# A change to a kernel

A Trainium2 kernel in Tile for eight cores. Each change is traced through the code before it is run; then its result is given, and at the end why.

## The inputs

From the reference program:

~~~python
kernel_name = 'mk_macaron_d1_jaxref_r8_d34b66'
~~~

The reference program's inputs, by name, type and shape, before any split over the cores:

~~~text
L0_attn_hidden_states: bfloat16 [1, 2048, 512]
L0_attn_Wq: bfloat16 [4096, 512]
L0_attn_Wk: bfloat16 [1024, 512]
L0_attn_Wv: bfloat16 [1024, 512]
L0_attn_Wo: bfloat16 [512, 4096]
L0_attn_Wg: bfloat16 [4096, 512]
L0_attn_Win: bfloat16 [32, 512]
L0_attn_dt_bias: bfloat16 [32]
L0_attn_A_log_bias: bfloat16 [32]
L0_attn_gnorm_w: bfloat16 [128]
L0_ffn_router_weight: bfloat16 [64, 512]
L0_ffn_router_bias: bfloat16 [64]
L0_ffn_expert_bias: bfloat16 [64, 512]
~~~

## The kernel

This version passes the check below.

~~~python
import numpy as np
import ml_dtypes
import concourse.bass as bass
import concourse.tile as tile
from concourse import mybir
BF = mybir.dt.bfloat16
F32 = mybir.dt.float32
ACT = mybir.ActivationFunctionType
ALU = mybir.AluOpType
PSUM = bass.MemoryType.PSUM
DRAM = bass.MemoryType.DRAM
GROUPS = [list(range(8))]
CORES = ("core_a", "core_b", "hbm")
P = 128
HID = 512
L = 2048
NCH = 16
NH = 4
def input_shard_spec():
    return {
        "L0_attn_Wq": (CORES, None),
        "L0_attn_Wk": (CORES, None),
        "L0_attn_Wv": (CORES, None),
        "L0_attn_Wg": (CORES, None),
        "L0_attn_Win": (CORES, None),
        "L0_attn_dt_bias": (CORES,),
        "L0_attn_A_log_bias": (CORES,),
        "L0_attn_Wo": (None, CORES),
    }
def _tables():
    inv = 1.0 / 10000.0 ** (np.arange(0, P, 2, dtype=np.float32) / P)
    ang = np.arange(L, dtype=np.float32)[None, :] * inv.astype(np.float32)[:, None]
    cos = np.concatenate([np.cos(ang), np.cos(ang)], 0)
    sin = np.concatenate([-np.sin(ang), np.sin(ang)], 0)
    idx = np.arange(P)
    b16 = lambda a: np.ascontiguousarray(a.astype(ml_dtypes.bfloat16))
    sel = np.zeros((P, 8, P), np.float32)
    for n in range(8):
        for s in range(8):
            for t in range(16):
                sel[s * 16 + t, n, n * 16 + t] = 1.0
    return dict(
        cs=b16(np.stack([cos, sin], 1)),
        ident=b16(np.eye(P)),
        ident32=np.eye(P, dtype=np.float32),
        ones=b16(np.full((P, P), 1.0 / P)),
        sel=b16(sel),
        tri=(idx[:, None] <= idx[None, :]).astype(np.float32),
        one32=np.ones((P, P), np.float32),
        mask=np.where(idx[None, :] >= idx[:, None], 0.0, -1e30).astype(np.float32),
    )
def kernel(tc: tile.TileContext, ins: dict, outs: list) -> None:
    from contextlib import ExitStack
    nc = tc.nc
    out = outs[0]
    x_d = ins["L0_attn_hidden_states"]
    with ExitStack() as es:
        const = es.enter_context(tc.tile_pool(name="const", bufs=1))
        big = es.enter_context(tc.tile_pool(name="big", bufs=1))
        work = es.enter_context(tc.tile_pool(name="work", bufs=2))
        small = es.enter_context(tc.tile_pool(name="small", bufs=4))
        psum = es.enter_context(tc.tile_pool(name="psum", bufs=1, space=PSUM))
        dram = es.enter_context(tc.tile_pool(name="dram", bufs=1, space=DRAM))
        def pst(tag, bufs, shape=(P, 512), dt=F32):
            return psum.tile(list(shape), dt, name="ps_" + tag, tag=tag, bufs=bufs)
        nc.scalar.preload_act_table_set("natural_log_exp_and_others")
        pid = nc.sync.partition_id()
        xv = x_d.rearrange("o (a n r t) h -> (o r) a n t h", a=2, n=8, r=8, t=16)
        xb = []
        for a in range(2):
            t = big.tile([P, HID], BF, name=f"xb{a}")
            nc.sync.dma_start(
                out=t[:],
                in_=xv[bass.ds(pid, 1), a].rearrange("o n t h -> (o n) t h"),
            )
            xb.append(t)
        tab = _tables()
        def load_const(name, dt):
            arr = tab[name]
            d = nc.inline_tensor(arr, name=f"c_{name}")
            t = const.tile(list(arr.shape), dt, name=name)
            nc.gpsimd.dma_start(out=t[:], in_=d[:])
            return t
        ident = load_const("ident", BF)
        rw = const.tile([64, HID], BF, name="rw")
        nc.sync.dma_start(out=rw[:], in_=ins["L0_ffn_router_weight"][:, :])
        eb = const.tile([64, HID], BF, name="eb")
        nc.sync.dma_start(out=eb[:], in_=ins["L0_ffn_expert_bias"][:, :])
        rb = const.tile([1, 64], BF, name="rb")
        nc.sync.dma_start(out=rb[:], in_=ins["L0_ffn_router_bias"][:].unsqueeze(0))
        onesrow = const.tile([1, P], BF, name="onesrow")
        nc.vector.memset(onesrow[:], 1.0)
        eps = const.tile([P, 1], F32, name="eps")
        nc.vector.memset(eps[:], 1e-5)
        def load_w(key, rows):
            nt = rows // P
            tag = {"Wq": "ktok", "Wg": "vtok", "Wo": "gate"}.get(key, "raw_" + key)
            t = big.tile([P, nt, HID], BF, name="raw_" + key, tag=tag, bufs=4 if tag == "gate" else 1)
            nc.sync.dma_start(
                out=t[:], in_=ins["L0_attn_" + key].rearrange("(a p) h -> p a h", p=P)
            )
            return t
        win = const.tile([NH, HID], BF, name="raw_Win")
        nc.sync.dma_start(out=win[:], in_=ins["L0_attn_Win"][:, :])
        wv = load_w("Wv", 128)
        wk = load_w("Wk", 128)
        wg = load_w("Wg", 512)
        wq = load_w("Wq", 512)
        wo = load_w("Wo", 512)
        dtb = const.tile([P, NH], BF, name="dtb")
        nc.sync.dma_start(out=dtb[:], in_=ins["L0_attn_dt_bias"][:].partition_broadcast(P))
        alog = const.tile([P, NH], BF, name="alog")
        nc.sync.dma_start(
            out=alog[:], in_=ins["L0_attn_A_log_bias"][:].partition_broadcast(P)
        )
        gw = const.tile([P, 1], BF, name="gw")
        nc.sync.dma_start(out=gw[:], in_=ins["L0_attn_gnorm_w"][:].unsqueeze(1))
        tri = load_const("tri", F32)
        one32 = load_const("one32", F32)
        ident32 = load_const("ident32", F32)
        mask = load_const("mask", F32)
        ones = load_const("ones", BF)
        cs_t = load_const("cs", BF)
        sel = load_const("sel", BF)
        rwT = const.tile([P, 4, 64], BF, name="rwT")
        pt = pst("proj", 2, (P, 4, 64), BF)
        for kt in range(4):
            nc.tensor.transpose(pt[:, kt, :], rw[:, kt * P : (kt + 1) * P], ident[:64, :64])
        nc.vector.tensor_copy(rwT[:], pt[:])
        def ln_stats(src, nm):
            st = small.tile([P, 6], F32, name="st", tag="st")
            nc.vector.bn_stats(st[:], src)
            mv = small.tile([P, 2], F32, name="mv", tag="mv")
            nc.vector.bn_aggr(mv[:], st[:])
            rs = small.tile([P, 1], F32, name="rs", tag="rs")
            nc.scalar.activation(rs[:], mv[:, 1:2], ACT.Ln, bias=eps[:])
            nc.scalar.activation(rs[:], rs[:], ACT.Exp, scale=-0.5)
            return mv, rs
        def normed_T(src, mv, rs, dst):
            h = work.tile([P, HID], BF, name="h", tag="h")
            nc.vector.tensor_scalar(
                h[:], src, mv[:, 0:1], rs[:], op0=ALU.subtract, op1=ALU.mult
            )
            p = pst("proj", 2, (P, 4, P), BF)
            for kt in range(4):
                nc.tensor.transpose(p[:, kt, :], h[:, kt * P : (kt + 1) * P], ident[:])
            nc.vector.tensor_copy(dst, p[:])
        def ffn(src, dst):
            for _ in ffn_steps(src, dst):
                pass
        def ffn_steps(src, dst):
            mv, rs = ln_stats(src, "f")
            yield
            hT = work.tile([P, 4, P], BF, name="hT", tag="hT")
            normed_T(src, mv, rs, hT[:])
            pl = pst("proj", 2, (P, 64))
            for kt in range(4):
                nc.tensor.matmul(pl[:], hT[:, kt, :], rwT[:, kt, :], start=kt == 0, stop=False)
            nc.tensor.matmul(pl[:], onesrow[:], rb[:], start=False, stop=True)
            m8 = small.tile([P, 8], F32, name="m8", tag="m8")
            nc.vector.max(m8[:], pl[:])
            nm = small.tile([P, 1], F32, name="nm", tag="nm")
            nc.vector.tensor_scalar(nm[:], m8[:, 0:1], -1.0, None, op0=ALU.mult)
            ex = small.tile([P, 64], F32, name="ex", tag="ex")
            z = small.tile([P, 1], F32, name="z", tag="z")
            nc.scalar.activation(ex[:], pl[:], ACT.Exp, bias=nm[:], accum_out=z[:])
            yield
            w = small.tile([P, 64], BF, name="w", tag="w")
            ws = small.tile([P, 1], F32, name="ws", tag="ws")
            nc.vector.scalar_tensor_tensor(
                w[:], pl[:], m8[:, 7:8], ex[:], op0=ALU.is_ge, op1=ALU.mult, accum_out=ws[:]
            )
            pw = pst("proj", 2, (64, P), BF)
            nc.tensor.transpose(pw[:], w[:], ident[:])
            wT = small.tile([64, P], BF, name="wT", tag="wT")
            nc.vector.tensor_copy(wT[:], pw[:])
            pm = pst("proj", 2)
            nc.tensor.matmul(pm[:], wT[:], eb[:], start=True, stop=True)
            s2 = small.tile([P, 1], F32, name="s2", tag="s2")
            nc.vector.tensor_scalar(z[:], z[:], 2.0, None, op0=ALU.mult)
            nc.vector.reciprocal(s2[:], z[:])
            u = small.tile([P, 1], F32, name="u", tag="u")
            nc.vector.scalar_tensor_tensor(
                u[:], ws[:], s2[:], rs[:], op0=ALU.mult, op1=ALU.mult
            )
            c = small.tile([P, 1], F32, name="c", tag="c")
            nc.vector.tensor_scalar(c[:], mv[:, 0:1], u[:], -1.0, op0=ALU.mult, op1=ALU.mult)
            nc.vector.tensor_scalar(u[:], u[:], 1.0, None, op0=ALU.add)
            t = work.tile([P, HID], F32, name="t", tag="fft", bufs=1)
            nc.vector.tensor_scalar(t[:], src, u[:], c[:], op0=ALU.mult, op1=ALU.add)
            nc.vector.scalar_tensor_tensor(
                dst, pm[:], s2[:], t[:], op0=ALU.mult, op1=ALU.add
            )
        def exchange(cc, k, dst, src, pattern, repeat):
            kw = dict(repeat=pattern) if repeat else dict(rearrange=pattern)
            inc = cc.remote_dma_broadcast_einops(dst, src, remote_sem=cc.sems[k], **kw)
            cc.wait_inc(cc.sems[k], inc, acquire=[dst])
        x1 = []
        every = []
        evs = [big.tile([P, 8, 4, P], BF, name=f"ev{a}", tag=f"ev{a}") for a in range(2)]
        cc1 = es.enter_context(ExitStack())
        ccg = cc1.enter_context(
            tc.collective(replica_groups=GROUPS, shared_outs=[e[:] for e in evs], sems=2)
        )
        for a in range(2):
            t = big.tile([P, HID], F32, name=f"x1_{a}")
            ffn(xb[a][:], t[:])
            x1.append(t)
            mv, rs = ln_stats(t[:], "n")
            hn = work.tile([P, 4, P], BF, name="hn", tag="hn")
            normed_T(t[:], mv, rs, hn[:])
            ev = evs[a]
            exchange(ccg, a, ev[:], hn[:], "R p k f -> S p R k f", True)
            hc = big.tile([P, 4, 8, P], BF, name=f"hc{a}")
            for kt in range(4):
                nc.vector.tensor_copy(
                    hc[:, kt].rearrange("p n (r t) -> p n r t", r=8),
                    ev[:, :, kt, :].rearrange("p r (n t) -> p n r t", n=8),
                )
            every.append(hc)
        cc1.close()
        recv = [big.tile([P, 8, HID], BF, name=f"recv{a}") for a in range(2)]
        fin = [big.tile([P, 8, HID], BF, name=f"fin{a}", tag=f"ev{a}") for a in range(2)]
        cc = es.enter_context(
            tc.collective(
                replica_groups=GROUPS,
                shared_outs=[t[:] for t in recv + fin],
                sems=10,
            )
        )
        def wT4(dst, srcs, scale=None):
            p = pst("proj", 2, (P, 4, P), BF)
            for i, s in enumerate(srcs):
                nc.tensor.transpose(p[:, i, :], s, ident[:])
            if scale is None:
                nc.scalar.copy(dst, p[:])
            else:
                nc.vector.tensor_scalar(dst, p[:], scale, None, op0=ALU.mult)
        sl = lambda i: slice(i * P, (i + 1) * P)
        wvT = const.tile([P, 4, 132], BF, name="wvT")
        wT4(wvT[:, :, 0:P], [wv[:, 0, sl(k)] for k in range(4)])
        pw_ = pst("proj", 2, (P, 4, NH), BF)
        for kt in range(4):
            nc.tensor.transpose(pw_[:, kt, :], win[:, sl(kt)], ident[:NH, :NH])
        nc.vector.tensor_copy(wvT[:, :, P : P + NH], pw_[:])
        wkT = const.tile([P, 4, P], BF, name="wkT")
        wT4(wkT[:], [wk[:, 0, sl(k)] for k in range(4)])
        wgT = const.tile([P, NH, 4, P], BF, name="wgT")
        wqT = const.tile([P, NH, 4, P], BF, name="wqT")
        woT = const.tile([P, NH, HID], BF, name="woT")
        for h in range(NH):
            wT4(wgT[:, h], [wg[:, h, sl(k)] for k in range(4)])
        for h in range(NH):
            wT4(wqT[:, h], [wq[:, h, sl(k)] for k in range(4)])
        gw32 = const.tile([P, 1], F32, name="gw32")
        nc.vector.tensor_copy(gw32[:], gw[:])
        for h in range(NH):
            wT4(
                woT[:, h, :].rearrange("p (a b) -> p a b", a=4),
                [wo[:, k, sl(h)] for k in range(4)],
                gw32[:],
            )
        nA = const.tile([P, NH], F32, name="nA")
        nc.scalar.activation(nA[:], alog[:], ACT.Exp)
        nc.vector.tensor_scalar(nA[:], nA[:], -1.0, None, op0=ALU.mult)
        gate, qT, qe, vw, dec = {}, {}, {}, {}, {}
        ktok = big.tile([P, NCH, P], BF, name="ktok", tag="ktok")
        vtok = big.tile([P, NCH, P], BF, name="vtok", tag="vtok")
        bcol = big.tile([P, NCH, NH], F32, name="bcol")
        cdec = big.tile([P, NCH, NH], F32, name="cdec")
        wcol = big.tile([P, NCH, NH], F32, name="wcol")
        def grp(g, kt):
            n0 = (g % 2) * 4
            return every[g // 2][:, kt, n0 : n0 + 4, :]
        def v_dt(half):
            ev = every[half]
            zt = small.tile([P, 8, NH], F32, name="zt", tag="zt", bufs=2)
            for n2 in range(4):
                p = pst("proj", 2, (P, 2, 256))
                for j in range(2):
                    n = n2 * 2 + j
                    for kt in range(4):
                        nc.tensor.matmul(
                            p[:, j, 0:132],
                            ev[:, kt, n, :],
                            wvT[:, kt, :],
                            start=kt == 0,
                            stop=kt == 3,
                        )
                c0 = half * 8 + n2 * 2
                nc.scalar.copy(vtok[:, c0 : c0 + 2, :], p[:, :, 0:P])
                nc.vector.tensor_tensor(
                    zt[:, n2 * 2 : n2 * 2 + 2, :],
                    p[:, :, P : P + NH],
                    dtb[:].unsqueeze(1).broadcast_to([P, 2, NH]),
                    op=ALU.add,
                )
            yield
            s32 = lambda nm: small.tile([P, 8, NH], F32, name=nm, tag=nm, bufs=2)
            na = s32("na")
            nc.vector.scalar_tensor_tensor(
                na[:], zt[:], -1.0, zt[:], op0=ALU.mult, op1=ALU.min
            )
            nc.scalar.activation(na[:], na[:], ACT.Exp)
            nc.scalar.activation(na[:], na[:], ACT.Ln, bias=1.0)
            dt = s32("dt")
            nc.vector.scalar_tensor_tensor(
                dt[:], zt[:], 0.0, na[:], op0=ALU.max, op1=ALU.add
            )
            g = s32("g")
            nc.vector.tensor_tensor(
                g[:], dt[:], nA[:].unsqueeze(1).broadcast_to([P, 8, NH]), op=ALU.mult
            )
            pg = pst("proj", 2, (P, 2, 32))
            gf = g[:].rearrange("p a b -> p (a b)")
            nc.tensor.matmul(pg[:, 0, :], tri[:], gf, start=True, stop=True)
            nc.tensor.matmul(pg[:, 1, :], one32[:], gf, start=True, stop=True)
            G = s32("G")
            Gf = G[:].rearrange("p a b -> p (a b)")
            nc.vector.tensor_copy(Gf, pg[:, 0, :])
            hs = slice(half * 8, half * 8 + 8)
            nc.scalar.activation(
                cdec[:, hs, :].rearrange("p a b -> p (a b)"), pg[:, 1, :], ACT.Exp
            )
            nc.vector.tensor_scalar(dt[:], dt[:], 1e-18, None, op0=ALU.max)
            nc.scalar.activation(dt[:], dt[:], ACT.Ln)
            nc.vector.tensor_tensor(bcol[:, hs, :], dt[:], G[:], op=ALU.subtract)
            wl = s32("wl")
            nc.vector.tensor_tensor(
                wl[:].rearrange("p a b -> p (a b)"),
                pg[:, 1, :],
                bcol[:, hs, :].rearrange("p a b -> p (a b)"),
                op=ALU.add,
            )
            nc.scalar.activation(wcol[:, hs, :], wl[:], ACT.Exp)
            pr = pst("proj", 2, (32, P))
            nc.tensor.transpose(pr[:], Gf, ident32[:])
            grow = small.tile([32, P], F32, name="grow", tag="grow", bufs=2)
            nc.vector.tensor_copy(grow[:], pr[:])
            erow = small.tile([32, P], BF, name="erow", tag="erow", bufs=2)
            nc.scalar.activation(erow[:], pr[:], ACT.Exp)
            gd = dram.tile([32, P], F32, name=f"gd{half}")
            ed = dram.tile([32, P], BF, name=f"ed{half}")
            nc.sync.dma_start(out=gd[:], in_=grow[:])
            nc.sync.dma_start(out=ed[:], in_=erow[:])
            gb[half] = (gd, ed)
        def bcast(c, gd, ed):
            rs = slice((c % 8) * 4, (c % 8) * 4 + 8)
            Gb = work.tile([P, 8 * P], F32, name="Gb", tag="Gb")
            eGb = work.tile([P, 8 * P], BF, name="eGb", tag="eGb")
            nc.sync.dma_start(
                out=Gb[:], in_=gd[rs, :].rearrange("a b -> (a b)").partition_broadcast(P)
            )
            nc.sync.dma_start(
                out=eGb[:], in_=ed[rs, :].rearrange("a b -> (a b)").partition_broadcast(P)
            )
            v = lambda t: t[:].rearrange("p (n h i) -> p n h i", n=2, h=NH)
            return v(Gb), v(eGb)
        def gates(g):
            gate[g] = big.tile([P, NH, 512], BF, name="gate", tag="gate", bufs=4)
            for h in range(NH):
                p = pst("proj", 2)
                for kt in range(4):
                    nc.tensor.matmul(
                        p[:], wgT[:, h, kt, :], grp(g, kt), start=kt == 0, stop=kt == 3
                    )
                nc.scalar.activation(
                    gate[g][:, h, :], p[:], ACT.Silu
                )
        def qk_steps(g):
            qT[g] = big.tile([P, NH + 1, 512], BF, name="qT", tag="qT", bufs=3)
            gs = slice(g * 512, (g + 1) * 512)
            for hs in ((0, 4), (1, 2), (3,)):
                nh = len(hs)
                raw = work.tile([P, 2, 512], BF, name="raw", tag="raw", bufs=3)
                sw = work.tile([P, 2, 512], BF, name="sw", tag="sw", bufs=3)
                for j, h in enumerate(hs):
                    p = pst("proj", 2)
                    for kt in range(4):
                        w = wkT[:, kt, :] if h == 4 else wqT[:, h, kt, :]
                        nc.tensor.matmul(p[:], w, grp(g, kt), start=kt == 0, stop=kt == 3)
                    nc.scalar.copy(raw[:, j, :], p[:])
                nc.sync.dma_start(out=sw[0:64, 0:nh], in_=raw[64:128, 0:nh])
                nc.sync.dma_start(out=sw[64:128, 0:nh], in_=raw[0:64, 0:nh])
                bc = lambda i: cs_t[:, i, gs].unsqueeze(1).broadcast_to([P, nh, 512])
                st = hs[1] - hs[0] if nh == 2 else 1
                dst = qT[g][:, hs[0] : hs[-1] + 1 : st, :]
                nc.vector.tensor_tensor(raw[:, 0:nh], raw[:, 0:nh], bc(0), op=ALU.mult)
                nc.vector.tensor_tensor(sw[:, 0:nh], sw[:, 0:nh], bc(1), op=ALU.mult)
                nc.vector.tensor_tensor(dst, raw[:, 0:nh], sw[:, 0:nh], op=ALU.add)
                if 4 in hs:
                    p = pst("proj", 2, (P, 4, P), BF)
                    for j in range(4):
                        nc.tensor.transpose(p[:, j, :], qT[g][:, NH, sl(j)], ident[:])
                    nc.vector.tensor_copy(ktok[:, g * 4 : g * 4 + 4, :], p[:])
                yield
        def decays(c, Gb, eGb):
            n = c % 2
            gm = work.tile([P, NH, P], F32, name="gm", tag="gm")
            nc.gpsimd.tensor_tensor(
                gm[:], Gb[:, n], mask[:].unsqueeze(1).broadcast_to([P, NH, P]), op=ALU.add
            )
            dec[c] = big.tile([P, NH, P], BF, name="dec", tag="dec", bufs=6)
            vw[c] = big.tile([P, NH, P], BF, name="vw", tag="vw", bufs=4)
            for h in range(NH):
                nc.scalar.activation(
                    dec[c][:, h, :], gm[:, h, :], ACT.Exp, bias=bcol[:, c, h : h + 1]
                )
            nc.gpsimd.tensor_tensor(
                vw[c][:],
                vtok[:, c, :].unsqueeze(1).broadcast_to([P, NH, P]),
                wcol[:, c, :].unsqueeze(2).broadcast_to([P, NH, P]),
                op=ALU.mult,
            )
        state = {}
        def scores(c):
            cs = sl(c % 4)
            qt = qT[c // 4]
            ps = pst("s", 1, (P, NH, P))
            nc.tensor.matmul(ps[:], qt[:, NH, cs], qt[:, 0:NH, cs], start=True, stop=True)
            sd = work.tile([P, NH, P], BF, name="sd", tag="sd")
            nc.vector.tensor_tensor(sd[:], ps[:], dec[c][:], op=ALU.mult)
            state["sd", c] = sd
            if c > 0:
                qe[c] = big.tile([P, NH, P], BF, name="qe", tag="qe", bufs=4)
                nc.vector.tensor_tensor(
                    qe[c][:],
                    qT[c // 4][:, 0:NH, sl(c % 4)],
                    bb[c // 2][1][:, c % 2],
                    op=ALU.mult,
                )
        def yout(c):
            cs = sl(c % 4)
            py = pst("y", 2, (P, NH, P))
            nc.tensor.matmul(
                py[:], vtok[:, c, :], state.pop(("sd", c))[:], start=True, stop=c == 0
            )
            if c > 0:
                sb = state["S"]
                for h in range(NH):
                    nc.tensor.matmul(
                        py[:, h, :], sb[:, h, :], qe[c][:, h, :], start=False, stop=h == NH - 1
                    )
            if c < NCH - 1:
                pc = pst("c", 1, (P, NH, P))
                nc.tensor.matmul(pc[:], ktok[:, c, :], vw[c][:], start=True, stop=True)
                sb = work.tile([P, NH, P], BF, name="sb", tag="sb")
                if c == 0:
                    nc.vector.tensor_copy(sb[:], pc[:])
                else:
                    for h in range(NH):
                        nc.vector.scalar_tensor_tensor(
                            sb[:, h, :],
                            state["S"][:, h, :],
                            cdec[:, c, h : h + 1],
                            pc[:, h, :],
                            op0=ALU.mult,
                            op1=ALU.add,
                        )
                state["S"] = sb
            sq = work.tile([P, NH, P], BF, name="sq", tag="sq")
            nc.scalar.activation(sq[:], py[:], ACT.Square)
            yg = work.tile([P, NH, P], BF, name="yg", tag="yg")
            nc.vector.tensor_tensor(yg[:], py[:], gate[c // 4][:, :, cs], op=ALU.mult)
            pss = pst("ss", 1, (P, NH, P))
            nc.tensor.matmul(pss[:], ones[:], sq[:], start=True, stop=True)
            state["y", c] = (yg, pss)
        def norm(c):
            yg, pss = state.pop(("y", c))
            lt = work.tile([P, NH, P], F32, name="lt", tag="lt", bufs=1)
            nc.scalar.activation(lt[:], pss[:], ACT.Ln, bias=eps[:])
            rr = work.tile([P, NH, P], BF, name="rr", tag="rr")
            nc.scalar.activation(rr[:], lt[:], ACT.Exp, scale=-0.5)
            nc.vector.tensor_tensor(yg[:], yg[:], rr[:], op=ALU.mult)
            state["yn", c] = yg
        def proj_out(c):
            yg = state.pop(("yn", c))
            po = pst("o", 1)
            for h in range(NH):
                nc.tensor.matmul(
                    po[:], yg[:, h, :], woT[:, h, :], start=h == 0, stop=h == NH - 1
                )
            if c % 2 == 0:
                state["o"] = work.tile([P, 2, HID], BF, name="ob", tag="ob")
            ob = state["o"]
            nc.scalar.copy(ob[:, c % 2, :], po[:])
            if c % 2 == 1:
                n = c % 8
                exchange(
                    cc,
                    c // 2,
                    recv[c // 8][:, n - 1 : n + 1, :],
                    ob[:],
                    "R (S t) c f -> S (R t) c f",
                    False,
                )
        ov = out.rearrange("o (a n r t) h -> (o a) n t r h", a=2, n=8, r=8, t=16)
        def finish_steps(a):
            pa = pst("proj", 2)
            for n in range(8):
                nc.tensor.matmul(pa[:], sel[:, n, :], recv[a][:, n, :], start=n == 0, stop=n == 7)
            x2 = work.tile([P, HID], F32, name="x2", tag="x2", bufs=1)
            nc.vector.tensor_tensor(x2[:], pa[:], x1[a][:], op=ALU.add)
            yield
            ob = work.tile([P, HID], BF, name="fo", tag="fo", bufs=1)
            yield from ffn_steps(x2[:], ob[:])
            exchange(cc, 8 + a, fin[a][:], ob[:], "R p f -> S p R f", True)
            for n in range(8):
                nc.sync.dma_start(out=ov[a, n], in_=fin[a][n * 16 : (n + 1) * 16])
            yield
        gb = [None, None]
        bb = {}
        def dec_step(c):
            if c >= NCH:
                return
            if c % 2 == 0:
                bb[c // 2] = bcast(c, *gb[c // 8])
            decays(c, *bb[c // 2])
        with tc.manual_schedule(engines={mybir.EngineType.Activation}):
            va = v_dt(0)
            next(va)
            list(va)
            gates(0)
            gates(1)
            list(qk_steps(0))
            vb = v_dt(1)
            next(vb)
            gates(2)
            gates(3)
            nc.scalar.preload_act_table_set("natural_log_exp_and_others")
            dec_step(0)
            dec_step(1)
            list(vb)
            fillers = []
            fa = None
            scores(0)
            for c in range(NCH):
                if c % 4 == 0 and c < 12:
                    fillers = qk_steps(c // 4 + 1)
                yout(c)
                dec_step(c + 2)
                if c + 1 < NCH:
                    if c % 4 == 3:
                        list(fillers)
                    else:
                        next(fillers, None)
                    scores(c + 1)
                norm(c)
                if c > 0:
                    proj_out(c - 1)
                if c == 10:
                    fa = finish_steps(0)
                if c >= 10:
                    next(fa, None)
            list(fa)
            proj_out(NCH - 1)
        list(finish_steps(1))
~~~

## The check

Each version is built for the chip and then run in the instruction-level simulator with its race detector on. The run must end, and the outputs must be finite and agree with the reference within bounds. A version can fail by a data race, a semaphore race, a deadlock, NaN or inf, wrong values, a read of memory that it has not written, or a refusal by the build. The simulator fills memory that was never written with NaN and refuses most reads of bytes that still belong to an earlier tile. Tile gives a tile its slot at its first write; tiles of one tag take their slots in the order in which the code first writes them, while other ready work may be reordered; a deadlock over slots is found when the kernel is built.

## Change 1, to the kernel above

~~~diff
--- before.py
+++ after.py
@@ -211,23 +211,15 @@
             normed_T(t[:], mv, rs, hn[:])
             ev = evs[a]
             exchange(ccg, a, ev[:], hn[:], "R p k f -> S p R k f", True)
-            hc = big.tile([P, 4, 8, P], BF, name=f"hc{a}")
+            every.append(big.tile([P, 4, 8, P], BF, name=f"hc{a}"))
+        cc1.close()
+        def hcopy(a):
             for kt in range(4):
                 nc.vector.tensor_copy(
-                    hc[:, kt].rearrange("p n (r t) -> p n r t", r=8),
-                    ev[:, :, kt, :].rearrange("p r (n t) -> p n r t", n=8),
+                    every[a][:, kt].rearrange("p n (r t) -> p n r t", r=8),
+                    evs[a][:, :, kt, :].rearrange("p r (n t) -> p n r t", n=8),
                 )
-            every.append(hc)
-        cc1.close()
         recv = [big.tile([P, 8, HID], BF, name=f"recv{a}") for a in range(2)]
-        fin = [big.tile([P, 8, HID], BF, name=f"fin{a}", tag=f"ev{a}") for a in range(2)]
-        cc = es.enter_context(
-            tc.collective(
-                replica_groups=GROUPS,
-                shared_outs=[t[:] for t in recv + fin],
-                sems=10,
-            )
-        )
         def wT4(dst, srcs, scale=None):
             p = pst("proj", 2, (P, 4, P), BF)
             for i, s in enumerate(srcs):
@@ -367,70 +359,91 @@
                 nc.scalar.activation(
                     gate[g][:, h, :], p[:], ACT.Silu
                 )
-        def qk_steps(g):
-            qT[g] = big.tile([P, NH + 1, 512], BF, name="qT", tag="qT", bufs=3)
+        def qk_unit(g, h):
+            if g not in qT:
+                qT[g] = big.tile([P, NH + 1, 512], BF, name="qT", tag="qT", bufs=3)
+            raw = work.tile([P, 512], BF, name="raw", tag="raw", bufs=4)
+            sw = work.tile([P, 512], BF, name="sw", tag="sw", bufs=4)
+            p = pst("proj", 2)
+            for kt in range(4):
+                w = wkT[:, kt, :] if h == 4 else wqT[:, h, kt, :]
+                nc.tensor.matmul(p[:], w, grp(g, kt), start=kt == 0, stop=kt == 3)
+            nc.scalar.copy(raw[:], p[:])
+            nc.sync.dma_start(out=sw[0:64], in_=raw[64:128])
+            nc.sync.dma_start(out=sw[64:128], in_=raw[0:64])
+            return g, h, raw, sw
+        def rope(unit):
+            g, h, raw, sw = unit
             gs = slice(g * 512, (g + 1) * 512)
-            for hs in ((0, 4), (1, 2), (3,)):
-                nh = len(hs)
-                raw = work.tile([P, 2, 512], BF, name="raw", tag="raw", bufs=3)
-                sw = work.tile([P, 2, 512], BF, name="sw", tag="sw", bufs=3)
-                for j, h in enumerate(hs):
-                    p = pst("proj", 2)
-                    for kt in range(4):
-                        w = wkT[:, kt, :] if h == 4 else wqT[:, h, kt, :]
-                        nc.tensor.matmul(p[:], w, grp(g, kt), start=kt == 0, stop=kt == 3)
-                    nc.scalar.copy(raw[:, j, :], p[:])
-                nc.sync.dma_start(out=sw[0:64, 0:nh], in_=raw[64:128, 0:nh])
-                nc.sync.dma_start(out=sw[64:128, 0:nh], in_=raw[0:64, 0:nh])
-                bc = lambda i: cs_t[:, i, gs].unsqueeze(1).broadcast_to([P, nh, 512])
-                st = hs[1] - hs[0] if nh == 2 else 1
-                dst = qT[g][:, hs[0] : hs[-1] + 1 : st, :]
-                nc.vector.tensor_tensor(raw[:, 0:nh], raw[:, 0:nh], bc(0), op=ALU.mult)
-                nc.vector.tensor_tensor(sw[:, 0:nh], sw[:, 0:nh], bc(1), op=ALU.mult)
-                nc.vector.tensor_tensor(dst, raw[:, 0:nh], sw[:, 0:nh], op=ALU.add)
-                if 4 in hs:
-                    p = pst("proj", 2, (P, 4, P), BF)
-                    for j in range(4):
-                        nc.tensor.transpose(p[:, j, :], qT[g][:, NH, sl(j)], ident[:])
-                    nc.vector.tensor_copy(ktok[:, g * 4 : g * 4 + 4, :], p[:])
-                yield
-        def decays(c, Gb, eGb):
-            n = c % 2
+            nc.vector.tensor_tensor(raw[:], raw[:], cs_t[:, 0, gs], op=ALU.mult)
+            nc.vector.tensor_tensor(sw[:], sw[:], cs_t[:, 1, gs], op=ALU.mult)
+            nc.vector.tensor_tensor(qT[g][:, h, :], raw[:], sw[:], op=ALU.add)
+        def k_transpose(g):
+            p = pst("proj", 2, (P, 4, P), BF)
+            for j in range(4):
+                nc.tensor.transpose(p[:, j, :], qT[g][:, NH, sl(j)], ident[:])
+            nc.vector.tensor_copy(ktok[:, g * 4 : g * 4 + 4, :], p[:])
+        bb = {}
+        gms = {}
+        gb = [None, None]
+        def p_gm(c):
+            if c >= NCH:
+                return
+            if c % 2 == 0:
+                bb[c // 2] = bcast(c, *gb[c // 8])
             gm = work.tile([P, NH, P], F32, name="gm", tag="gm")
             nc.gpsimd.tensor_tensor(
-                gm[:], Gb[:, n], mask[:].unsqueeze(1).broadcast_to([P, NH, P]), op=ALU.add
-            )
+                gm[:],
+                bb[c // 2][0][:, c % 2],
+                mask[:].unsqueeze(1).broadcast_to([P, NH, P]),
+                op=ALU.add,
+            )
+            gms[c] = gm
+        def a_dec(c):
+            if c >= NCH:
+                return
+            gm = gms.pop(c)
             dec[c] = big.tile([P, NH, P], BF, name="dec", tag="dec", bufs=6)
-            vw[c] = big.tile([P, NH, P], BF, name="vw", tag="vw", bufs=4)
             for h in range(NH):
                 nc.scalar.activation(
                     dec[c][:, h, :], gm[:, h, :], ACT.Exp, bias=bcol[:, c, h : h + 1]
                 )
+        def p_vw(c):
+            if c >= NCH - 1:
+                return
+            vw[c] = big.tile([P, NH, P], BF, name="vw", tag="vw", bufs=4)
             nc.gpsimd.tensor_tensor(
                 vw[c][:],
                 vtok[:, c, :].unsqueeze(1).broadcast_to([P, NH, P]),
                 wcol[:, c, :].unsqueeze(2).broadcast_to([P, NH, P]),
                 op=ALU.mult,
             )
+        def p_qe(c):
+            if c >= NCH or c == 0:
+                return
+            qe[c] = big.tile([P, NH, P], BF, name="qe", tag="qe", bufs=4)
+            nc.gpsimd.tensor_tensor(
+                qe[c][:],
+                qT[c // 4][:, 0:NH, sl(c % 4)],
+                bb[c // 2][1][:, c % 2],
+                op=ALU.mult,
+            )
         state = {}
-        def scores(c):
+        def t_scores(c):
+            if c >= NCH:
+                return
             cs = sl(c % 4)
             qt = qT[c // 4]
             ps = pst("s", 1, (P, NH, P))
             nc.tensor.matmul(ps[:], qt[:, NH, cs], qt[:, 0:NH, cs], start=True, stop=True)
+            state["s", c] = ps
+        def v_sd(c):
+            if c >= NCH:
+                return
             sd = work.tile([P, NH, P], BF, name="sd", tag="sd")
-            nc.vector.tensor_tensor(sd[:], ps[:], dec[c][:], op=ALU.mult)
+            nc.vector.tensor_tensor(sd[:], state.pop(("s", c))[:], dec[c][:], op=ALU.mult)
             state["sd", c] = sd
-            if c > 0:
-                qe[c] = big.tile([P, NH, P], BF, name="qe", tag="qe", bufs=4)
-                nc.vector.tensor_tensor(
-                    qe[c][:],
-                    qT[c // 4][:, 0:NH, sl(c % 4)],
-                    bb[c // 2][1][:, c % 2],
-                    op=ALU.mult,
-                )
-        def yout(c):
-            cs = sl(c % 4)
+        def t_y(c):
             py = pst("y", 2, (P, NH, P))
             nc.tensor.matmul(
                 py[:], vtok[:, c, :], state.pop(("sd", c))[:], start=True, stop=c == 0
@@ -441,59 +454,86 @@
                     nc.tensor.matmul(
                         py[:, h, :], sb[:, h, :], qe[c][:, h, :], start=False, stop=h == NH - 1
                     )
-            if c < NCH - 1:
-                pc = pst("c", 1, (P, NH, P))
-                nc.tensor.matmul(pc[:], ktok[:, c, :], vw[c][:], start=True, stop=True)
-                sb = work.tile([P, NH, P], BF, name="sb", tag="sb")
-                if c == 0:
-                    nc.vector.tensor_copy(sb[:], pc[:])
-                else:
-                    for h in range(NH):
-                        nc.vector.scalar_tensor_tensor(
-                            sb[:, h, :],
-                            state["S"][:, h, :],
-                            cdec[:, c, h : h + 1],
-                            pc[:, h, :],
-                            op0=ALU.mult,
-                            op1=ALU.add,
-                        )
-                state["S"] = sb
+            state["py", c] = py
+        def t_cs(c):
+            if c >= NCH - 1:
+                return
+            pc = pst("c", 1, (P, NH, P))
+            nc.tensor.matmul(pc[:], ktok[:, c, :], vw[c][:], start=True, stop=True)
+            state["pc"] = pc
+        def v_S(c):
+            if c >= NCH - 1:
+                return
+            pc = state.pop("pc")
+            sb = work.tile([P, NH, P], BF, name="sb", tag="sb")
+            if c == 0:
+                nc.vector.tensor_copy(sb[:], pc[:])
+            else:
+                for h in range(NH):
+                    nc.vector.scalar_tensor_tensor(
+                        sb[:, h, :],
+                        state["S"][:, h, :],
+                        cdec[:, c, h : h + 1],
+                        pc[:, h, :],
+                        op0=ALU.mult,
+                        op1=ALU.add,
+                    )
+            state["S"] = sb
+        def a_sq(c):
             sq = work.tile([P, NH, P], BF, name="sq", tag="sq")
-            nc.scalar.activation(sq[:], py[:], ACT.Square)
+            nc.scalar.activation(sq[:], state["py", c][:], ACT.Square)
+            state["sq", c] = sq
+        def v_yg(c):
             yg = work.tile([P, NH, P], BF, name="yg", tag="yg")
-            nc.vector.tensor_tensor(yg[:], py[:], gate[c // 4][:, :, cs], op=ALU.mult)
+            nc.vector.tensor_tensor(
+                yg[:], state.pop(("py", c))[:], gate[c // 4][:, :, sl(c % 4)], op=ALU.mult
+            )
+            state["yg", c] = yg
+        def t_ss(c):
             pss = pst("ss", 1, (P, NH, P))
-            nc.tensor.matmul(pss[:], ones[:], sq[:], start=True, stop=True)
-            state["y", c] = (yg, pss)
-        def norm(c):
-            yg, pss = state.pop(("y", c))
+            nc.tensor.matmul(
+                pss[:], ones[:], state.pop(("sq", c))[:], start=True, stop=True
+            )
+            state["ss", c] = pss
+        def a_rr(c):
             lt = work.tile([P, NH, P], F32, name="lt", tag="lt", bufs=1)
-            nc.scalar.activation(lt[:], pss[:], ACT.Ln, bias=eps[:])
+            nc.scalar.activation(lt[:], state.pop(("ss", c))[:], ACT.Ln, bias=eps[:])
             rr = work.tile([P, NH, P], BF, name="rr", tag="rr")
             nc.scalar.activation(rr[:], lt[:], ACT.Exp, scale=-0.5)
-            nc.vector.tensor_tensor(yg[:], yg[:], rr[:], op=ALU.mult)
-            state["yn", c] = yg
-        def proj_out(c):
-            yg = state.pop(("yn", c))
+            state["rr", c] = rr
+        def v_yn(c):
+            if c < 0:
+                return
+            yg = state["yg", c]
+            nc.vector.tensor_tensor(yg[:], yg[:], state.pop(("rr", c))[:], op=ALU.mult)
+        def t_o(c):
+            if c < 0:
+                return
+            yg = state.pop(("yg", c))
             po = pst("o", 1)
             for h in range(NH):
                 nc.tensor.matmul(
                     po[:], yg[:, h, :], woT[:, h, :], start=h == 0, stop=h == NH - 1
                 )
+            state["po", c] = po
+        def a_ob(c):
+            if c < 0:
+                return
             if c % 2 == 0:
                 state["o"] = work.tile([P, 2, HID], BF, name="ob", tag="ob")
-            ob = state["o"]
-            nc.scalar.copy(ob[:, c % 2, :], po[:])
-            if c % 2 == 1:
-                n = c % 8
-                exchange(
-                    cc,
-                    c // 2,
-                    recv[c // 8][:, n - 1 : n + 1, :],
-                    ob[:],
-                    "R (S t) c f -> S (R t) c f",
-                    False,
-                )
+            nc.scalar.copy(state["o"][:, c % 2, :], state.pop(("po", c))[:])
+        def send(c):
+            if c < 0 or c % 2 == 0:
+                return
+            n = c % 8
+            exchange(
+                cc,
+                c // 2,
+                recv[c // 8][:, n - 1 : n + 1, :],
+                state["o"][:],
+                "R (S t) c f -> S (R t) c f",
+                False,
+            )
         ov = out.rearrange("o (a n r t) h -> (o a) n t r h", a=2, n=8, r=8, t=16)
         def finish_steps(a):
             pa = pst("proj", 2)
@@ -508,50 +548,93 @@
             for n in range(8):
                 nc.sync.dma_start(out=ov[a, n], in_=fin[a][n * 16 : (n + 1) * 16])
             yield
-        gb = [None, None]
-        bb = {}
-        def dec_step(c):
-            if c >= NCH:
-                return
-            if c % 2 == 0:
-                bb[c // 2] = bcast(c, *gb[c // 8])
-            decays(c, *bb[c // 2])
-        with tc.manual_schedule(engines={mybir.EngineType.Activation}):
+        ET = mybir.EngineType
+        with tc.manual_schedule(
+            engines={ET.Activation, ET.PE, ET.DVE, ET.Pool}
+        ):
+            hcopy(0)
             va = v_dt(0)
             next(va)
             list(va)
+            p_gm(0)
+            pend = [qk_unit(0, 4), qk_unit(0, 0)]
+            p_gm(1)
+            p_vw(0)
+            p_vw(1)
+            for h in (1, 2, 3):
+                u = qk_unit(0, h)
+                rope(pend.pop(0))
+                pend.append(u)
             gates(0)
+            for u in pend:
+                rope(u)
+            pend = []
             gates(1)
-            list(qk_steps(0))
+            k_transpose(0)
+            hcopy(1)
+            fin = [
+                big.tile([P, 8, HID], BF, name=f"fin{a}", tag=f"ev{a}") for a in range(2)
+            ]
+            cc = es.enter_context(
+                tc.collective(
+                    replica_groups=GROUPS,
+                    shared_outs=[t[:] for t in recv + fin],
+                    sems=10,
+                )
+            )
             vb = v_dt(1)
             next(vb)
             gates(2)
             gates(3)
             nc.scalar.preload_act_table_set("natural_log_exp_and_others")
-            dec_step(0)
-            dec_step(1)
+            p_qe(1)
+            a_dec(0)
+            t_scores(0)
+            v_sd(0)
+            p_gm(2)
+            a_dec(1)
             list(vb)
-            fillers = []
+            units = [(g, h) for g in (1, 2, 3) for h in (4, 0, 1, 2, 3)]
+            pend = [qk_unit(*units.pop(0)) for _ in range(2)]
+            pace = {0: 2, 1: 1, 2: 1, 3: 1, 4: 1, 5: 2, 6: 1, 7: 1, 8: 1, 9: 2}
             fa = None
-            scores(0)
+            done_k = []
             for c in range(NCH):
-                if c % 4 == 0 and c < 12:
-                    fillers = qk_steps(c // 4 + 1)
-                yout(c)
-                dec_step(c + 2)
-                if c + 1 < NCH:
-                    if c % 4 == 3:
-                        list(fillers)
-                    else:
-                        next(fillers, None)
-                    scores(c + 1)
-                norm(c)
-                if c > 0:
-                    proj_out(c - 1)
-                if c == 10:
+                t_y(c)
+                t_scores(c + 1)
+                t_cs(c)
+                a_sq(c)
+                a_ob(c - 2)
+                a_dec(c + 2)
+                v_yn(c - 1)
+                v_sd(c + 1)
+                v_S(c)
+                v_yg(c)
+                for u in pend:
+                    rope(u)
+                    if u[1] == 4:
+                        done_k.append(u[0])
+                pend = []
+                for _ in range(pace.get(c, 0)):
+                    pend.append(qk_unit(*units.pop(0)))
+                if done_k and c % 4 == 2:
+                    k_transpose(done_k.pop(0))
+                t_ss(c)
+                a_rr(c)
+                t_o(c - 1)
+                p_qe(c + 2)
+                p_vw(c + 2)
+                p_gm(c + 3)
+                send(c - 2)
+                if c == 11:
                     fa = finish_steps(0)
-                if c >= 10:
+                if c >= 11:
                     next(fa, None)
+            c = NCH
+            a_ob(c - 2)
+            v_yn(c - 1)
+            t_o(c - 1)
+            a_ob(c - 1)
+            send(c - 1)
             list(fa)
-            proj_out(NCH - 1)
         list(finish_steps(1))
~~~

### Trace

1. Hunks in order.
   - The `hc` copies become `hcopy(a)`, called after `cc1.close()`.
   - `fin` (tags `ev0`, `ev1`) and the collective `cc` move after `hcopy(1)`.
   - `qk_steps` becomes `qk_unit`/`rope`/`k_transpose`: `raw`, `sw` [P,512] with 4 slots.
   - `decays` is split into `p_gm`, `a_dec`, `p_vw`; `qe` moves from Vector to Pool in `p_qe`.
   - `scores`, `yout`, `norm`, `proj_out` are split into `t_`, `v_`, `a_` parts and `send`, passing tiles through `state`.
   - The manual order covers Activation, PE, DVE and Pool, with a new loop, `pace` table and tail.

2. Names. `gb`, `bb`, `gms` are bound before `v_dt` and `p_gm` run. `finish_steps` uses `fin` and `cc`, which are locals of the same function, bound before c=11. `send` first acts at c=3 (`send(1)`), after `cc` exists. No name is missing.

3. Is `hc` read before it is written? `hcopy(0)` precedes `v_dt(0)`. `qk_unit(0,*)`, `gates(0)` and `gates(1)` read `every[0]` only, since `g // 2` is 0. `hcopy(1)` precedes `v_dt(1)`, `gates(2)`, `gates(3)`. Group 1 units read `every[0]`, groups 2 and 3 read `every[1]`. Each read follows its writer.

4. Does reading `evs` after `cc1.close()` lose the wait? Arrival is attached by `cc.wait_inc(cc.sems[k], inc, acquire=[dst])` inside `exchange`, still before the close, and `dst` is the tile that `hcopy` reads. What the close itself emits is not printed. The `ev` tile keeps its slot until its last accessor, now `hcopy`; `fin[a]` shares the tag and is created after `hcopy(1)`, so a local slot handover follows those reads. A peer's write into `fin` depends on the ready signal of `cc`, entered after that point. The printed lines show no hole; the unseen close is a residual risk.

5. Groups and `pace`. `units` holds 15; two go before the loop and the paces sum to 2+1+1+1+1+2+1+1+1+2=13, so `units.pop(0)` never empties early.
   - Before loop: (1,4),(1,0), roped at c=0. c=0 issues (1,1),(1,2), roped at c=1. c=1 issues (1,3), roped at c=2.
   - `p_qe(4)` comes at the end of c=2 and `t_scores(4)` at c=3: qT[1] is complete.
   - c=2 issues (2,4), c=3 (2,0), c=4 (2,1), c=5 (2,2),(2,3), roped at c=6; `p_qe(8)` is later in c=6.
   - c=6 issues (3,4), c=7 (3,0), c=8 (3,1), c=9 (3,2),(3,3), roped at c=10 before `p_qe(12)`.

   Every head is present when read. `done_k` gets 1 at c=0, 2 at c=3, 3 at c=7; `k_transpose` runs at c=2, 6, 10, ahead of `t_cs(4)`, `t_cs(8)`, `t_cs(12)`.

6. Slots of `qT` (3). qT[3] is first written at c=7. Readers of qT[0] are `k_transpose(0)`, `t_scores(0..3)` (last at c=2) and `p_qe(1..3)` (last at c=1). The slot is free earlier in every engine's order.

7. Could `gm`, `Gb` or `eGb` (2 slots each) block a fixed Pool order?
   - gm0 and gm1 are written, `a_dec(0)` precedes `p_gm(2)`, `a_dec(1)` precedes `p_gm(3)` at c=0; `a_dec(c+2)` precedes `p_gm(c+4)` of iteration c+1.
   - bb[2] is loaded by `p_gm(4)` at c=1; bb[0] was last read by `p_gm(1)` and `p_qe(1)`, both before the loop. bb[3] at c=3 needs bb[1], last read by `p_qe(3)` at c=1 and `p_gm(3)` at c=0. bb[4] at c=5 uses `gb[1]`, set by `list(vb)`.

   All releases lie earlier in program order.

8. PSUM tags at c, c+1 and the tail: proj 2, s 1, y 2, c 1, ss 1, o 1 make 8 banks, unchanged.
   - s: `t_scores(c+1)` follows `v_sd(c)` of the preceding iteration.
   - c: `t_cs(c)` and `v_S(c)` are in one iteration. ss: `t_ss(c)`, then `a_rr(c)`.
   - o: `a_ob(c-2)` is written before `t_o(c-1)`, so the single bank is released first. Tail: `a_ob(14)`, `v_yn(15)`, `t_o(15)`, `a_ob(15)`, `send(15)`.
   - y: py(c) is read by `a_sq(c)` and `v_yg(c)` in the same trip.

   Since each release precedes the next need, four in-order queues cannot wait in a circle here.

9. `proj` around the generator. `fa` starts at c=11: pa; c=12: statistics; c=13: pl, held over the yield; c=14: pw, pm and the exchange; c=15 finds it finished. The last unit is at c=9 and the last `k_transpose` at c=10, so nothing else asks for `proj` while pl is held. At c=14 pw takes the second slot, and pl's last reader (`scalar_tensor_tensor`) precedes it, so pm has room.

10. Work tiles.
    - yg (2): yg(c+2) is written at c+2, after `t_o(c)` at c+1.
    - sb (2): `v_S(c)` reuses S(c-2), last read by `t_y(c-1)` and `v_S(c-1)`. `t_y(c)` precedes `v_S(c)`, so `state["S"]` is S(c-1), the right state.
    - rr(c) is read by `v_yn(c)` at c+1; lt closes within `a_rr`.
    - raw and sw: at most three units live against 4 slots.
    - vw and qe, 4 slots, run two ahead; vw[15] is neither made nor read. dec, 6 slots, runs two ahead.

11. Operands. `p_qe` on Pool takes bf16 qT and eGb from SBUF and writes SBUF. The Trainium skill's PSUM page forbids Pool operands in PSUM; none is there. `rope` multiplies [P,512] by `cs_t[:, 0, gs]`, equal shapes. The GPSIMD page warns that successive Pool instructions are no barrier between cores; every Pool operand here starts at partition 0 and stays on its own partitions, and no Pool op reads another Pool op's output.

12. Sends. `send(c-2)` acts at odd c with chunks c-3 and c-2 in `state["o"]`; the new `ob` is made only by `a_ob` at the next even c. Semaphore index `c // 2` runs 0..7, then 8+a; sems=10. recv[0] is complete after `send(7)` at c=9, before `finish_steps(0)` at c=11. If waits sit in a now fixed queue, all cores send in the same order, each send ahead of its wait, so no cross-core circle arises.

13. Activation tables: `v_dt(0)` precedes the Silu gates; the preload stands after `gates(3)` and before `a_dec(0)`. Space: raw and sw fall from 12 KiB to 8 KiB per partition; nothing else grows. The `gate` tag's fifth tile, gate[3], reuses Wo's slot, whose transposes lie before the region.

14. Weighing. No trip yields a missing writer, wrong index or circular slot. The riskiest new access is the read of `evs` after `cc1.close()`, closed by `acquire=[dst]` in `exchange`; the collective entered inside the manual region is next, and its internals are not printed. The forecast is a pass.

Verdict before the run: it passes the check (chance of passing: 76 in 100).

### Result

The version passed the check.

## Why change 1 passed

A near version read memory that it had not written, or went out of bounds:

~~~text
concourse.bass_interp.WorkerFailure: Worker process crashed during simulation: 2 (exit code 1), 3 (exit code 1), 4 (exit code 1), 5 (exit code 1), 6 (exit code 1), 7 (exit code 1), 8 (exit code 1)
Worker 2 raised RuntimeError: Attempt to read data for sbuf tensor qT_809 (id: 144) accessed memory that's partially uninitialized
(The other workers' errors are in this exception's `raised`, and on stderr.)
~~~

From that version to this one:

~~~diff
--- before.py
+++ after.py
@@ -596,5 +596,6 @@
             list(vb)
             units = [(g, h) for g in (1, 2, 3) for h in (4, 0, 1, 2, 3)]
-            pace = {0: 2, 1: 2, 2: 1, 3: 1, 4: 1, 5: 1, 6: 2, 7: 1, 8: 1, 9: 1, 10: 2}
+            pend = [qk_unit(*units.pop(0)) for _ in range(2)]
+            pace = {0: 2, 1: 1, 2: 1, 3: 1, 4: 1, 5: 2, 6: 1, 7: 1, 8: 1, 9: 2}
             fa = None
             done_k = []
@@ -622,6 +623,5 @@
                 a_rr(c)
                 t_o(c - 1)
-                p_qe(c + 1 if c else 0)
-                p_qe(2) if c == 0 else None
+                p_qe(c + 2)
                 p_vw(c + 2)
                 p_gm(c + 3)
~~~

The easiest break is the order in which heads reach `qT`. In each trip `t_scores(c + 1)` stands before `for u in pend:` with `rope(u)`, so all five heads of a group must be roped one trip before its first scores. `t_scores(4)` is issued at c=3 and reads `qt[:, 0:NH, cs]`.

Here `pend = [qk_unit(*units.pop(0)) for _ in range(2)]` starts (1,4) and (1,0) before the loop. With `0: 2, 1: 1`, the last unit, (1,3), is issued at c=1 and roped at c=2. Groups 2 and 3 finish at c=6 and c=10, ahead of `t_scores(8)` at c=7 and `t_scores(12)` at c=11.

The near version has no units before the loop. Its pace `0: 2, 1: 2, 2: 1` issues (1,3) at c=2 and ropes it at c=3, after `t_scores(4)`. Head 3 of that tile is then unwritten, which fits `qT_809` being "partially uninitialized"; the message does not name the reader, but `t_scores(4)` is the first instruction in the code's order that reads an unwritten head. The changed `p_qe` lines are not the fault: the near version's `p_qe(4)`, at the end of c=3, comes after the rope of (1,3). Its groups 2 and 3 are late in the same way (not run).

The deciding rule comes from the code's order and the message: a write placed after a read cannot supply it.

On a chip. No chip run of this version is shown, and a pass in the simulator leaves that open.

The trace in hindsight. The forecast was right. Step 5 decided it: two units before the loop plus 13 paced make 15, and its rope trips c=2, 6 and 10 recount correctly.

Step 11 is too wide only if a DMA issued from Pool is counted in "no Pool op reads another Pool op's output": `p_gm` reads `mask`, which `load_const` fills through `nc.gpsimd.dma_start`. Among Pool compute instructions, which that step is about, the words hold.

Step 12's "If waits sit in a now fixed queue" rested on a guess. By default `cc.wait_inc` executes nothing and holds no engine; later accesses to the `acquire=` buffers wait.

Steps 4 and 14 left the unseen close and entry of the collectives open. The pass settles those doubts for the simulator only. Step 14 named the `evs` read as riskiest, while the near version broke at the `qT` order of step 5.

To carry over. When projection work is spread over a loop by a pace table, list for each group the trip that writes its last head and the trip of its first read, and compare their positions inside the trip as well as the trip numbers.
